# A change to a kernel

A Trainium2 kernel in raw Bass. Each change is traced through the code before it is run; then its result is given, and at the end why.

## The inputs

From the reference program:

~~~python
kernel_name = 'mk_perceiver_d1_seqx_r2_c8b27d'
~~~

The reference program's inputs, by name, type and shape:

~~~text
x: float32 [1, 512, 512]
ctx_1024: float32 [1, 8192, 512]
fside_BxSxS2_0: float32 [1, 512, 8192]
L0_xattn_Wq: float32 [512, 512]
L0_xattn_bq: float32 [512]
L0_xattn_Wk: float32 [512, 512]
L0_xattn_bk: float32 [512]
L0_xattn_Wv: float32 [512, 512]
L0_xattn_bv: float32 [512]
L0_xattn_beta_risk: float32 []
L0_xattn_beta_prio: float32 []
L0_xattn_beta_impl: float32 []
L0_attn_W_qkv: float32 [1536, 512]
L0_attn_b_qkv: float32 [1536]
L0_ffn_gate_w: float32 [8, 512]
L0_ffn_experts_gate_up: float32 [8, 1408, 512]
L0_ffn_experts_down: float32 [8, 512, 704]
L0_ffn_shared_gate_w: float32 [1408, 512]
L0_ffn_shared_up_w: float32 [1408, 512]
L0_ffn_shared_down_w: float32 [512, 1408]
L0_ffn_shared_expert_gate_w: float32 [1, 512]
~~~

## The kernel

This version passes the check below. Parts that the changes do not touch are left out, as marked.

~~~python
from contextlib import ExitStack
import concourse.bass as bass
from concourse import mybir
F32 = mybir.dt.float32
F32R = mybir.dt.float32r
ALU = mybir.AluOpType
ACT = mybir.ActivationFunctionType
AX_X = mybir.AxisListType.X
P = 128
D = 512
S = 512
T = 8192
KC = D // P
ST = S // P
CT = T // P
# ... lines 16 to 35 stand in the diff
        base = 16512
        def at(name, shape, dt, kb):
            return nc.alloc_sbuf_tensor_at(name, shape, dt, offset=base + int(kb * KB))
        def sem(name):
            return scope.enter_context(nc.semaphore(name))
        x = at("x", [P, ST, D], F32, 0)
        ident = at("ident", [P, P], F32, 8)
        ones = at("ones", [P, P], F32, 8.5)
        causal = at("causal", [P, P], F32, 9)
# ... lines 45 to 55 left out
        rinv = at("rinv", [P, ST], F32, 10.5)
        betas = at("betas", [P, 3], F32, 10.53125)
        lg = at("lg", [P, ST, E + 1], F32, 10.5625)
# ... lines 59 to 64 stand in the diff
        shift = at("shift", [P, S], F32, 30)
        ring1 = at("ring1", [P, U, 2, D], F32, 32)
        ring2 = at("ring2", [P, R2, 2, D], F32, 48)
# ... lines 68 to 71 left out
        p32 = at("p32", [P, 2, 2, S], F32, 32)
        p_hi = at("p_hi", [P, 2, 2, S], F32R, 40)
        p_lo = at("p_lo", [P, 2, 2, S], F32R, 64)
# ... lines 75 to 81 stand in the diff
        wk_lo = at("wk_lo", [P, KC, D], F32R, 100)
        wq = at("wq", [P, KC, D], F32, 116)
# ... lines 84 to 103 left out
        ln = at("ln", [P, ST, D], F32, 174)
# ... lines 105 to 109 left out
        kT = at("kT", [P, KC, S], F32, 20)
        v = at("v", [P, ST, D], F32, 32)
# ... lines 112 to 139 stand in the diff
        lnT_psum, lnT_ready = sem("lnT_psum"), sem("lnT_ready")
        wqhi_ready, wqlo_ready, wkhi_ready, wklo_ready = sem("wqhi_ready"), sem("wqlo_ready"), sem("wkhi_ready"), sem("wklo_ready")
        lnT_lo_ready, q_psum, q_ready, qlo_ready = sem("lnT_lo_ready"), sem("q_psum"), sem("q_ready"), sem("qlo_ready")
        qk_psum, qk_ready = sem("qk_psum"), sem("qk_ready")
        late_hi, late_lo, cT_lo_ready = sem("late_hi"), sem("late_lo"), sem("cT_lo_ready")
# ... lines 145 to 147 left out
        maxT_psum, diag_ready, maxb_psum, shift_ready = sem("maxT_psum"), sem("diag_ready"), sem("maxb_psum"), sem("shift_ready")
        shifted, exp_done, p_hi_ready, p_lo_ready, summed = sem("shifted"), sem("exp_done"), sem("p_hi_ready"), sem("p_lo_ready"), sem("summed")
        hi2_ready, lo2_ready, pv_done = sem("hi2_ready"), sem("lo2_ready"), sem("pv_done")
        sum_psum, cT_even, cT_odd, o_psum = sem("sum_psum"), sem("cT_even"), sem("cT_odd"), sem("o_psum")
        sum_read = sem("sum_read")
# ... lines 153 to 166 stand in the diff
            sp.dma_start(x[:, :, :], x_in.rearrange("(t p) d -> p t d", p=P)).then_inc(x_loaded, 16)
            sp.dma_start(wq[:, :, :], wq_in).then_inc(wq_loaded, 16)
            sp.dma_start(wk[:, :, :], wk_in).then_inc(wk_loaded, 16)
            for s in range(U):
                sp.dma_start(ring1[:, s, :, :], stream1[s]).then_inc(ring1_full[s], 16)
# ... lines 172 to 177 left out
            def refill2(first, last):
                with sp.Fori(first, last) as g:
                    for s in range(R2):
                        sp.wait_ge(lo2_ready, g * R2 + (s - R2 + 1))
                        sp.dma_start(ring2[:, s, :, :], ctx_in[g * R2 + s]).then_inc(ring2_full[s], 16)
            refill2(1, 4)
            sp.wait_ge(exp_done, 6)
            sp.dma_start(wqkv[:, :, :], wqkv_in).then_inc(wqkv_loaded, 16)
# ... lines 186 to 201 stand in the diff
            sp.wait_ge(out_stored, 16 * ST)
        @block.gpsimd
        def _(pool):
            steps = [0]
            def step(ins):
                steps[0] += 1
                ins.then_inc(pool_step, 1)
                pool.wait_ge(pool_step, steps[0])
            step(pool.memset(ident[:, :], 0.0))
            step(pool.affine_select(out=ident[:, :], in_=ident[:, :], compare_op=ALU.not_equal, fill=1.0,
                                    base=0, pattern=[[-1, P]], channel_multiplier=1))
            step(pool.memset(ones[:, :], 1.0))
            step(pool.memset(causal[:, :], 0.0))
            step(pool.affine_select(out=causal[:, :], in_=causal[:, :], compare_op=ALU.is_ge, fill=NEG,
                                    base=0, pattern=[[-1, P]], channel_multiplier=1))
            step(pool.memset(lower[:, :], 1.0))
            low = lower[:, :].rearrange("p (e j) -> p e j", j=E)
            pool.affine_select(out=low, in_=low, compare_op=ALU.is_gt, fill=0.0,
                               base=0, pattern=[[1, E], [-1, E]], channel_multiplier=0).then_inc(consts_ready, 1)
# ... lines 221 to 232 left out
            for k in range(KC):
                pool.wait_ge(late_hi, k + 1)
                pool.tensor_tensor(wqkv_lo[:, k, :], wqkv[:, k, :], wqkv_hi[:, k, :].bitcast(F32),
                                   ALU.subtract).then_inc(late_lo, 1)
            for k in range(0, KC, 2):
# ... lines 238 to 248 stand in the diff
            act.dma_start(betas[:, :], betas_in.to_broadcast([P, 3])).then_inc(small_loaded, 16)
            act.dma_start(gate[:, :, :], gate_in).then_inc(small_loaded, 16)
            act.dma_start(bv_b[:, :], bv_in.to_broadcast([P, D])).then_inc(small_loaded, 16)
# ... lines 252 to 254 left out
            def evacuate_lnT(n, i, st, to, bank):
                cut = slice(st * P, (st + 1) * P)
                act.wait_ge(lnT_psum, (n - 1) * ST + i + 1)
                turned = ps[:, bank + st, :].rearrange("p (k c) -> p k c", k=KC)
# ... lines 259 to 321 left out
            def evacuate_pT(n, i):
                w = (i + 1) * P
                act.wait_ge(pT_psum, n + 1)
                act.activation(pT[:, i, 0:w], ps[:, i, 0:w], ACT.Copy).then_inc(pT_ready, 1)
            for n, i in enumerate(DOWN):
                exponentials(n, i)
# ... lines 328 to 364 stand in the diff
            pe.sem_inc(pv_done, 2)
            pe.sem_inc(down_done, CREDIT)
            def turn_ln(n, i, st, src, bank):
                pe.wait_ge(ln_ready, (n - 1) * ST + i + 1)
                for k in range(KC):
                    mm = pe.transpose(ps[:, bank + st, k * P:(k + 1) * P], src[:, st, k * P:(k + 1) * P],
                                      ident[:, :])
                mm.then_inc(lnT_psum, 1)
            def product(bank, width, lhs, rhs, terms):
                for k in range(terms):
                    mm = pe.matmul(ps[:, bank, 0:width], lhs(k), rhs(k), start=(k == 0), stop=(k == terms - 1))
                return mm
            def split_product(bank, width, lhs, rhs, terms):
                for k in range(terms):
                    (lh, ll), (rh, rl) = lhs(k), rhs(k)
                    pe.matmul(ps[:, bank, 0:width], lh, rh, start=(k == 0), stop=False)
                    pe.matmul(ps[:, bank, 0:width], lh, rl, start=False, stop=False)
                    mm = pe.matmul(ps[:, bank, 0:width], ll, rh, start=False, stop=(k == terms - 1))
                return mm
            def both(hi, lo, k, a, b):
                return hi[:, k, a:b], lo[:, k, a:b]
# ... lines 386 to 493 left out
            def turn_probs(n, i):
                pe.wait_ge(probs_ready, n + 1)
                for k in range(i + 1):
                    mm = pe.transpose(ps[:, i, k * P:(k + 1) * P], probs[:, i, k * P:(k + 1) * P], ident[:, :])
# ... lines 498 to 506 left out
            for n, st in enumerate(DOWN):
                turn_ln(3, n, st, ln, 0)
            for n, st in enumerate(DOWN):
                pe.wait_ge(lnT_ready, 2 * ST + n + 1)
                for k in range(KC):
# ... lines 512 to 563 stand in the diff
            def step(ins):
                steps[0] += 1
                ins.then_inc(dve_step, 1)
                dve.wait_ge(dve_step, steps[0])
# ... lines 568 to 580 left out
            def low_lnT(n, i, st, hi, lo, bank):
                cut = slice(st * P, (st + 1) * P)
                dve.wait_ge(lnT_ready, (n - 1) * ST + i + 1)
                turned = ps[:, bank + st, :].rearrange("p (k c) -> p k c", k=KC)
# ... lines 585 to 713 left out
            ge = cmp_ge[:, :, :].rearrange("p t (e j) -> p t e j", j=E)
            dve.tensor_tensor(gt, other, own, ALU.is_gt)
            step(dve.tensor_tensor(ge, other, own, ALU.is_ge))
            step(dve.tensor_tensor(cmp_ge[:, :, :], cmp_ge[:, :, :],
# ... lines 718 to 772 stand in the diff
           L0_ffn_shared_down_w, L0_ffn_shared_expert_gate_w):
    import numpy as np
    import concourse.bacc as bacc
    from concourse.bass_utils import run_bass_kernel_spmd
    def rows(w):
        w = np.asarray(w)
        return w.reshape(w.shape[0] // P, P, w.shape[1]).transpose(1, 0, 2)
    def columns(b):
        return np.asarray(b).reshape(-1, P).T
    ctx = np.asarray(ctx_1024)[0].reshape(CT, P, KC, P)
# ... lines 783 to 795 stand in the diff
        "stream1": stream1,
        "ctx_in": ctx.reshape(CT // 2, 2, P, D).transpose(0, 2, 1, 3),
        "wq_in": rows(np.asarray(L0_xattn_Wq).T),
        "wk_in": rows(L0_xattn_Wk),
# ... lines 800 to 806 stand in the diff
        "betas_in": np.stack([np.asarray(L0_xattn_beta_risk), np.asarray(L0_xattn_beta_prio),
                              np.asarray(L0_xattn_beta_impl)]).reshape(1, 3),
    }
    given = {name: np.ascontiguousarray(a) for name, a in given.items()}
# ... lines 811 to 814 left out
    perceiver_layer(nc, out=result, **args)
    r = run_bass_kernel_spmd(nc, [given], core_ids=[0])
    return r.results[0]["result"].reshape(1, S, D)
~~~

## The check

Each version is built for the chip and then run in the instruction-level simulator with its race detector on. The run must end, and the outputs must be finite and agree with the reference within bounds. A version can fail by a data race, a semaphore race, a deadlock, NaN or inf, wrong values, a read of memory that it has not written, or a refusal by the build. The simulator fills memory that was never written with NaN and refuses most reads of bytes that still belong to an earlier tile. The race detector takes semaphore waits and drains, with what follows from them, as order. Queue order serves between TensorE's matmuls and transposes, except in the row-tile case below; on another engine it does not order a compute instruction's write after an earlier compute instruction's read, whatever the distance. It also counts as data races, when nothing orders them, two engines on one PSUM bank and 32-partition quadrant, reads included; two matmuls from different row tiles of one tiling mode into one bank and quadrant; and two Pool instructions in which different Q7 cores both read or both write the same 16 partitions, the cores being counted from each operand's start partition. A wait on an engine's compute instruction covers its earlier compute instructions. Most reads of SBUF or PSUM bytes last written under another tensor's name are refused, padding included.

## Change 1, to the kernel above

~~~diff
--- before.py
+++ after.py
@@ -16,20 +16,22 @@
 U = 4
 E = 8
 NI = 704
-GROUPS = E // 2 + 1
-GT = 2 * NI // P
-MIX = NI // P
-WB = 3 * (E // 2) + 1
+SH = 11
+ET = 6
+HALF = NI - (ET - 1) * P
+CAP = 256
+RAW = 6
+FAR = 1024.0
 EPS = 1e-5
 SCALE = float(D) ** -0.5
 NEG = -1.0e30
-WB_BANKS = (4, 6, 7)
-HL = 4
+HL = 3
 R2 = 4
 DOWN = tuple(reversed(range(ST)))
 SB = 4
-CREDIT = 4
-def perceiver_layer(nc, x_in, stream1, ctx_in, wq_in, wk_in, wv_in, wqkv_in, gate_in, ffn_in,
+CREDIT = 3
+def perceiver_layer(nc, x_in, stream1, ctx_in, wq_in, wk_in, wv_in, wqkv_in, gate_in, shared_in, full_in,
+                    half_up_in, half_down_in,
                     cols_in, bv_in, bqkv_in, betas_in, out):
     with ExitStack() as scope:
         KB = 1024
@@ -59,6 +61,9 @@
         ex = at("ex", [P, ST, E + 1], F32, 10.75)
         wn = at("wn", [P, ST, E + 1], F32, 11)
         rank = at("rank", [P, ST, E], F32, 11.25)
+        taken = at("taken", [P, ST, E], F32, 11.375)
+        zero16 = at("zero16", [P, P], mybir.dt.bfloat16, 11.5)
+        place = at("place", [P, ST, E + 1], F32, 11.75)
         qk_hi = at("qk_hi", [P, KC, S], F32R, 12)
         qk_lo = at("qk_lo", [P, KC, S], F32R, 20)
         runmax = at("runmax", [P, S], F32, 28)
@@ -75,7 +80,6 @@
         expsum = at("expsum", [P, 2, S], F32, 72)
         att = at("att", [P, CT, S], F32, 76)
         qb = at("qb", [P, S], F32, 204)
-        zero16 = at("zero16", [P, P], mybir.dt.bfloat16, 206)
         wq_hi = at("wq_hi", [P, KC, D], F32R, 76)
         wq_lo = at("wq_lo", [P, KC, D], F32R, 84)
         wk_hi = at("wk_hi", [P, KC, D], F32R, 92)
@@ -112,28 +116,45 @@
         probs = at("probs", [P, ST, S], F32, 40)
         pT = at("pT", [P, ST, S], F32, 48)
         bqkv_b = at("bqkv_b", [P, D], F32, 198)
-        raw = at("raw", [P, GT, 3, D], F32, 108)
         w_hi = at("w_hi", [P, HL, 3, D], F32R, 12)
-        w_lo = at("w_lo", [P, HL, 3, D], F32R, 36)
-        h_hi = at("h_hi", [P, 2, S], F32R, 60)
-        h_lo = at("h_lo", [P, 2, S], F32R, 64)
-        gated = at("gated", [P, 2, S], F32, 68)
-        hid32 = at("hid32", [P, 2, S], F32, 72)
-        ln3T = at("ln3T", [P, KC, S], F32, 60)
+        w_lo = at("w_lo", [P, HL, 3, D], F32R, 30)
+        h_hi = at("h_hi", [P, 2, S], F32R, 48)
+        h_lo = at("h_lo", [P, 2, S], F32R, 52)
+        gated = at("gated", [P, 2, S], F32, 56)
+        hid32 = at("hid32", [P, 2, S], F32, 60)
+        ln3T = at("ln3T", [P, KC, S], F32, 64)
+        raw = at("raw", [P, RAW, 3, D], F32, 72)
+        pick = at("pick", [P, E * ST, CAP], F32R, 108)
+        back = at("back", [P, 2, S], F32R, 140)
+        t_hi = at("t_hi", [P, ST, D], F32R, 144)
+        t_lo = at("t_lo", [P, ST, D], F32R, 152)
+        y32 = at("y32", [P, 2, D], F32, 160)
+        y_hi = at("y_hi", [P, 2, D], F32R, 164)
+        y_lo = at("y_lo", [P, 2, D], F32R, 168)
+        wb = at("wb", [P, S], F32, 172)
         l_hi = at("l_hi", [P, KC, S], F32R, 182)
         l_lo = at("l_lo", [P, KC, S], F32R, 190)
-        wb = at("wb", [P, WB, S], F32, 76)
-        wT_hi = at("wT_hi", [P, S], F32R, 102)
-        wT_lo = at("wT_lo", [P, S], F32R, 104)
-        sel = at("sel", [P, WB, P], F32R, 198)
-        cmp_gt = at("cmp_gt", [P, ST, E * E], F32, 72)
-        cmp_ge = at("cmp_ge", [P, ST, E * E], F32, 73)
+        xg_hi = at("xg_hi", [P, 2, KC, CAP], F32R, 182)
+        xg_lo = at("xg_lo", [P, 2, KC, CAP], F32R, 190)
+        sel = at("sel", [P, E + 1, P], F32R, 198)
+        before = at("before", [P, P], F32, 202.5)
+        pT_hi = at("pT_hi", [P, S], F32R, 203)
+        pT_lo = at("pT_lo", [P, S], F32R, 205)
+        cmp_gt = at("cmp_gt", [P, ST, E * E], F32, 64)
+        cmp_ge = at("cmp_ge", [P, ST, E * E], F32, 65)
+        up_half = at("up_half", [HALF, CAP], F32, 64)
+        w_parts = at("w_parts", [P, ST * E, 2], F32R, 66)
+        w_slot = at("w_slot", [P, E * 2], F32, 66.25)
+        most = at("most", [P, 1], F32, 66.375)
+        flag = at("flag", [P, 1], mybir.dt.int32, 66.4375)
+        slot_col = at("slot_col", [P, 2], F32, 66.5)
+        slot_row = at("slot_row", [P, CAP], F32, 67)
         ps = scope.enter_context(nc.psum_tensor("ps", [P, 8, 512], F32))
         x_loaded, wq_loaded, wk_loaded, small_loaded = sem("x_loaded"), sem("wq_loaded"), sem("wk_loaded"), sem("small_loaded")
         wv_loaded, wqkv_loaded, bqkv_loaded, out_stored = sem("wv_loaded"), sem("wqkv_loaded"), sem("bqkv_loaded"), sem("out_stored")
         ring1_full = [sem(f"ring1_full{s}") for s in range(U)]
         ring2_full = [sem(f"ring2_full{s}") for s in range(R2)]
-        raw_full = [sem(f"raw_full{s}") for s in range(GT)]
+        raw_full = [sem(f"raw_full{s}") for s in range(RAW)]
         pool_step, dve_step = sem("pool_step"), sem("dve_step")
         consts_ready = sem("consts_ready")
         var_ready, std_ready, ln_ready = sem("var_ready"), sem("std_ready"), sem("ln_ready")
@@ -153,14 +174,17 @@
         qkv_psum, qk2_ready, v_ready = sem("qkv_psum"), sem("qk2_ready"), sem("v_ready")
         sc_psum, nbias_ready, probs_ready, pT_psum, pT_ready, y_psum = sem("sc_psum"), sem("nbias_ready"), sem("probs_ready"), sem("pT_psum"), sem("pT_ready"), sem("y_psum")
         split3_ready, logit_psum, logit_ready, gexp_ready, wn_ready = sem("split3_ready"), sem("logit_psum"), sem("logit_ready"), sem("gexp_ready"), sem("wn_ready")
-        wT_psum, wT_ready, wb_psum, wb_even, wb_odd = sem("wT_psum"), sem("wT_ready"), sem("wb_psum"), sem("wb_even"), sem("wb_odd")
+        taken_ready, place_psum, place_ready, turned_psum, turned_ready = sem("taken_ready"), sem("place_psum"), sem("place_ready"), sem("turned_psum"), sem("turned_ready")
+        iota_ready, flag_ready, wb_psum, wb_ready = sem("iota_ready"), sem("flag_ready"), sem("wb_psum"), sem("wb_ready")
+        t_hi_ready, t_lo_ready, pick_ready = sem("t_hi_ready"), sem("t_lo_ready"), sem("pick_ready")
+        gather_hi_psum, gather_lo_psum, xg_hi_ready, xg_lo_ready = sem("gather_hi_psum"), sem("gather_lo_psum"), sem("xg_hi_ready"), sem("xg_lo_ready")
+        w_slot_psum, w_slot_ready, place_b_psum, back_ready = sem("w_slot_psum"), sem("w_slot_ready"), sem("place_b_psum"), sem("back_ready")
+        y32_ready, y_hi_ready, y_lo_ready, scatter_psum, added = sem("y32_ready"), sem("y_hi_ready"), sem("y_lo_ready"), sem("scatter_psum"), sem("added")
         whi_ready, wlo_ready, g_psum, u_psum = sem("whi_ready"), sem("wlo_ready"), sem("g_psum"), sem("u_psum")
         silu_done, prod_done, hid_done, hhi_ready, h_ready, down_done = sem("silu_done"), sem("prod_done"), sem("hid_done"), sem("hhi_ready"), sem("h_ready"), sem("down_done")
         y_ready = sem("y_ready")
-        def split_reuse(j):
-            return 3 if j < 3 else 7 if j == 3 else HL
-        def pair_reuse(j):
-            return 1 if j == 0 else 3 if j == 1 else 2
+        def first_tile(e):
+            return e * ET + SH
         block = scope.enter_context(nc.Block())
         @block.sync
         def _(sp):
@@ -186,16 +210,26 @@
             sp.wait_ge(exp_done, 8)
             sp.dma_start(wv[:, :, :], wv_in).then_inc(wv_loaded, 16)
             refill2(4, CT // 2 // R2)
-            sp.wait_ge(o_psum, ST)
-            for j in (8, 9, 10):
-                sp.dma_start(raw[:, j, :, :], ffn_in[j]).then_inc(raw_full[j], 16)
-            sp.wait_ge(qkv_psum, ST + 2 * KC)
-            for j in range(8):
-                sp.dma_start(raw[:, j, :, :], ffn_in[j]).then_inc(raw_full[j], 16)
-            with sp.Fori(1, GROUPS) as g:
-                for j in range(GT):
-                    sp.wait_ge(wlo_ready, g * GT + (j - GT + 1))
-                    sp.dma_start(raw[:, j, :, :], ffn_in[g * GT + j]).then_inc(raw_full[j], 16)
+            sp.wait_ge(late_lo, KC + 2)
+            sp.wait_ge(sum_psum, 1)
+            for n in range(SH):
+                if n >= RAW:
+                    sp.wait_ge(wlo_ready, n - RAW + 1)
+                sp.dma_start(raw[:, n % RAW, :, :], shared_in[n]).then_inc(raw_full[n % RAW], 16)
+            def experts(number):
+                with sp.Fori(0, E) as e:
+                    for j in range(ET):
+                        slot = (SH + j) % RAW
+                        sp.wait_ge(wlo_ready, e * ET + (first_tile(number * E) + j - RAW + 1))
+                        if j < ET - 1:
+                            sp.dma_start(raw[:, slot, :, :], full_in[e * (ET - 1) + j]).then_inc(raw_full[slot], 16)
+                        else:
+                            sp.dma_start(raw[:, slot, 0, :], half_up_in[e]).then_inc(raw_full[slot], 16)
+                            sp.dma_start(raw[0:HALF, slot, 1, :], half_down_in[e]).then_inc(raw_full[slot], 16)
+            experts(0)
+            sp.wait_ge(flag_ready, 1)
+            with sp.If(sp.value_load(flag[0:1, 0:1], min_val=0, max_val=1) > 0):
+                experts(1)
             for st in range(ST):
                 sp.wait_ge(y_ready, st + 1)
                 sp.dma_start(out[st * P:(st + 1) * P, :], x[:, st, :]).then_inc(out_stored, 16)
@@ -238,11 +272,33 @@
                 pool.wait_ge(late_hi, KC + k // 2 + 1)
                 pool.tensor_tensor(wv_lo[:, k:k + 2, :], wv[:, k:k + 2, :], wv_hi[:, k:k + 2, :].bitcast(F32),
                                    ALU.subtract).then_inc(late_lo, 1)
-            with pool.Fori(0, GROUPS) as g:
-                for j in range(GT):
-                    pool.wait_ge(whi_ready, g * GT + (j + 1))
-                    pool.tensor_tensor(w_lo[:, j % HL, :, :], raw[:, j, :, :], w_hi[:, j % HL, :, :].bitcast(F32),
-                                       ALU.subtract).then_inc(wlo_ready, 1)
+            pool.wait_ge(logit_psum, 1)
+            pool.iota(slot_row[:, :], pattern=[[1, CAP]], base=0, channel_multiplier=0,
+                      allow_small_or_imprecise_dtypes=True).then_inc(iota_ready, 1)
+            pool.iota(slot_col[:, :], pattern=[[P, 2]], base=0, channel_multiplier=1,
+                      allow_small_or_imprecise_dtypes=True).then_inc(iota_ready, 1)
+            def low_parts(n, slot, w_slot_):
+                pool.wait_ge(whi_ready, n + 1)
+                pool.tensor_tensor(w_lo[:, w_slot_, :, :], raw[:, slot, :, :], w_hi[:, w_slot_, :, :].bitcast(F32),
+                                   ALU.subtract).then_inc(wlo_ready, 1)
+            def experts(number):
+                with pool.Fori(0, E) as e:
+                    for j in range(ET):
+                        if j < ET - 1:
+                            low_parts(e * ET + (first_tile(number * E) + j), (SH + j) % RAW, (SH + j) % HL)
+                            continue
+                        slot, w = (SH + j) % RAW, (SH + j) % HL
+                        pool.wait_ge(whi_ready, e * ET + (first_tile(number * E) + j + 1))
+                        pool.tensor_tensor(w_lo[:, w, 0, :], raw[:, slot, 0, :], w_hi[:, w, 0, :].bitcast(F32),
+                                           ALU.subtract)
+                        pool.tensor_tensor(w_lo[0:HALF, w, 1, :], raw[0:HALF, slot, 1, :],
+                                           w_hi[0:HALF, w, 1, :].bitcast(F32), ALU.subtract).then_inc(wlo_ready, 1)
+            for n in range(SH):
+                low_parts(n, n % RAW, n % HL)
+            experts(0)
+            pool.wait_ge(flag_ready, 1)
+            with pool.If(pool.value_load(flag[0:1, 0:1], min_val=0, max_val=1) > 0):
+                experts(1)
         @block.scalar
         def _(act):
             act.dma_start(cols[:, 0:16], cols_in).then_inc(small_loaded, 16)
@@ -328,37 +384,94 @@
                 if n >= 1:
                     evacuate_pT(n - 1, DOWN[n - 1])
             evacuate_pT(ST - 1, DOWN[ST - 1])
-            def high_parts(g, j):
-                act.wait_ge(down_done, g * GT + (j - split_reuse(j) + 1 + CREDIT))
-                act.wait_ge(raw_full[j], g * 16 + 16)
-                act.activation(w_hi[:, j % HL, :, :], raw[:, j, :, :], ACT.Copy).then_inc(whi_ready, 1)
-            def silu(g, j):
-                act.wait_ge(g_psum, g * GT + (j + 1))
-                act.wait_ge(prod_done, g * GT + (j - pair_reuse(j) + 1 + CREDIT))
-                act.activation(gated[:, j % 2, :], ps[:, j % 2, :], ACT.Silu).then_inc(silu_done, 1)
-            def group(g, last):
-                for j in range(GT):
-                    silu(g, j)
-                    if j + 2 < GT:
-                        high_parts(g, j + 2)
-                    elif not last:
-                        high_parts(g + 1, j + 2 - GT)
+            def high_parts(n, k, fill, half=False):
+                slot, w = k % RAW, k % HL
+                act.wait_ge(down_done, n + (1 - HL + CREDIT))
+                act.wait_ge(raw_full[slot], fill)
+                if half:
+                    act.activation(w_hi[:, w, 0, :], raw[:, slot, 0, :], ACT.Copy)
+                    act.activation(w_hi[0:HALF, w, 1, :], raw[0:HALF, slot, 1, :], ACT.Copy).then_inc(whi_ready, 1)
+                else:
+                    act.activation(w_hi[:, w, :, :], raw[:, slot, :, :], ACT.Copy).then_inc(whi_ready, 1)
+            def shared_high(n):
+                if n < SH:
+                    high_parts(n, n, 16 * (n // RAW + 1))
+            def expert_high(e, j):
+                e, j = e + j // ET, j % ET
+                shared = len([n for n in range(SH) if n % RAW == (SH + j) % RAW])
+                half = j == ET - 1
+                high_parts(e * ET + (SH + j), SH + j, (e * 32 + (shared * 16 + 32)) if half else (e * 16 + (shared * 16 + 16)), half)
+            def silu(n, k, width, half=False):
+                act.wait_ge(g_psum, n + 1)
+                act.wait_ge(prod_done, n + (1 - 2 + CREDIT))
+                p = k % 2
+                if half:
+                    act.activation(up_half[:, :], ps[HALF:2 * HALF, p, 0:width], ACT.Copy)
+                    act.activation(gated[0:HALF, p, 0:width], ps[0:HALF, p, 0:width], ACT.Silu).then_inc(silu_done, 1)
+                else:
+                    act.activation(gated[:, p, 0:width], ps[:, p, 0:width], ACT.Silu).then_inc(silu_done, 1)
+            def gathered(e, slot, banks):
+                act.wait_ge(gather_hi_psum, e + 1)
+                act.activation(xg_hi[:, slot, :, :].rearrange("p k c -> p (k c)"),
+                               ps[:, banks:banks + 2, :].rearrange("p a b -> p (a b)"), ACT.Copy).then_inc(xg_hi_ready, 1)
+            def weigh(e, index):
+                act.wait_ge(down_done, e * ET + (SH + ET + CREDIT))
+                act.wait_ge(w_slot_ready, index)
+                for s in range(2):
+                    col = w_slot[:, bass.ds(e_local(e, index) * 2 + s, 1)]
+                    act.activation(y32[:, s, :], ps[:, 2 + s, :], ACT.Copy, scale=col).then_inc(y32_ready, 1)
+                act.wait_ge(y32_ready, e * 2 + 2)
+                act.activation(y_hi[:, :, :], y32[:, :, :], ACT.Copy).then_inc(y_hi_ready, 1)
+            def e_local(e, index):
+                return e - (index - 1) * E
+            def expert(e, slot, index, first=False, last=False):
+                k = SH + slot * ET
+                for j in range(ET):
+                    if j == 0 and not first:
+                        weigh(e - 1, index)
+                    silu(e * ET + (SH + j), k + j, CAP, j == ET - 1)
+                    if not (last and j + 2 >= ET):
+                        expert_high(e, j + 2)
+                    if j == 2 and not last:
+                        gathered(e + 1, 1 - slot, 4)
+                if last:
+                    weigh(e, index)
+            def experts(number):
+                base = number * E
+                gathered(base, 0, 0)
+                if number:
+                    expert_high(base, 0)
+                    expert_high(base, 1)
+                expert(base, 0, number + 1, first=True)
+                expert(base + 1, 1, number + 1)
+                with act.Fori(1, E // 2 - 1) as h:
+                    for slot in range(2):
+                        expert(h * 2 + (base + slot), slot, number + 1)
+                expert(base + E - 2, 0, number + 1)
+                expert(base + E - 1, 1, number + 1, last=True)
             for n, st in enumerate(DOWN):
                 root(3, n, st)
             act.wait_ge(y_psum, ST)
-            high_parts(0, 0)
+            shared_high(0)
             for n, st in enumerate(DOWN):
                 evacuate_lnT(3, n, st, ln3T, 0)
-            high_parts(0, 1)
+            shared_high(1)
             act.wait_ge(logit_ready, 1)
             act.activation(ex[:, :, 0:E], lg[:, :, 0:E], ACT.Exp).then_inc(gexp_ready, 1)
             act.activation(ex[:, :, E], lg[:, :, E], ACT.Exp, scale=-1.0).then_inc(gexp_ready, 1)
-            for m in range(0, WB, 2):
-                act.wait_ge(wb_psum, m + 1)
-                act.activation(wb[:, m, :], ps[:, WB_BANKS[m % 3], :], ACT.Copy).then_inc(wb_even, 1)
-            with act.Fori(0, GROUPS - 1) as g:
-                group(g, False)
-            group(GROUPS - 1, True)
+            act.activation(t_hi[:, :, :], ln[:, :, :], ACT.Copy).then_inc(t_hi_ready, 1)
+            act.wait_ge(wb_psum, 1)
+            act.activation(wb[:, :], ps[:, 7, :], ACT.Copy).then_inc(wb_ready, 1)
+            for n in range(SH):
+                silu(n, n, S)
+                if n + 2 < SH:
+                    shared_high(n + 2)
+                else:
+                    expert_high(0, n + 2 - SH)
+            experts(0)
+            act.wait_ge(flag_ready, 1)
+            with act.If(act.value_load(flag[0:1, 0:1], min_val=0, max_val=1) > 0):
+                experts(1)
         @block.tensor
         def _(pe):
             pe.sem_inc(s_psum, 2)
@@ -512,52 +625,149 @@
                     mm = pe.matmul(ps[:, 4, 16 * st:16 * st + E + 1], ln3T[:, k, st * P:(st + 1) * P], gate[:, k, :],
                                    start=(k == 0), stop=(k == KC - 1))
             mm.then_inc(logit_psum, 1)
-            def up(g, j):
-                n = g * GT
-                pe.wait_ge(whi_ready, n + (j + 1))
-                pe.wait_ge(wlo_ready, n + (j + 1))
-                pe.wait_ge(prod_done, n + (j - pair_reuse(j) + 1 + CREDIT))
-                for part, bank, done in ((0, j % 2, g_psum), (1, 2 + j % 2, u_psum)):
-                    for k in range(KC):
-                        hi, lo = (w[:, j % HL, part, k * P:(k + 1) * P] for w in (w_hi, w_lo))
-                        pe.matmul(ps[:, bank, :], hi, l_hi[:, k, :], start=(k == 0), stop=False)
-                        pe.matmul(ps[:, bank, :], hi, l_lo[:, k, :], start=False, stop=False)
-                        mm = pe.matmul(ps[:, bank, :], lo, l_hi[:, k, :], start=False, stop=(k == KC - 1))
-                    mm.then_inc(done, 1)
-            def down(g, j):
-                pe.wait_ge(h_ready, g * GT + (j + 1))
+            def wait_split(n):
+                pe.wait_ge(whi_ready, n + 1)
+                pe.wait_ge(wlo_ready, n + 1)
+                pe.wait_ge(prod_done, n + (1 - 2 + CREDIT))
+            def up_shared(n):
+                wait_split(n)
+                for part, bank, done in ((0, n % 2, g_psum), (1, 2 + n % 2, u_psum)):
+                    split_product(bank, S, lambda k: tuple(w[:, n % HL, part, k * P:(k + 1) * P] for w in (w_hi, w_lo)),
+                                  lambda k: both(l_hi, l_lo, k, 0, S), KC).then_inc(done, 1)
+            def down_shared(n):
+                pe.wait_ge(h_ready, n + 1)
                 for st in range(ST):
-                    hi, lo = (h[:, j % 2, st * P:(st + 1) * P] for h in (h_hi, h_lo))
+                    hi, lo = (h[:, n % 2, st * P:(st + 1) * P] for h in (h_hi, h_lo))
                     for a, b in ((hi, w_hi), (hi, w_lo), (lo, w_hi)):
-                        mm = pe.matmul(ps[:, 4 + st, :], a, b[:, j % HL, 2, :], start=False, stop=False,
+                        mm = pe.matmul(ps[:, 4 + st, :], a, b[:, n % HL, 2, :], start=False, stop=(n == SH - 1),
                                        skip_group_check=True)
                 mm.then_inc(down_done, 1)
+            def up(e, j, slot):
+                n, k = e * ET + (SH + j), SH + slot * ET + j
+                wait_split(n)
+                for part in range(1 if j == ET - 1 else 2):
+                    out_ = ps[:, k % 2, part * CAP:(part + 1) * CAP]
+                    for c in range(KC):
+                        hi, lo = (w[:, k % HL, part, c * P:(c + 1) * P] for w in (w_hi, w_lo))
+                        pe.matmul(out_, hi, xg_hi[:, slot, c, :], start=(c == 0), stop=False)
+                        pe.matmul(out_, hi, xg_lo[:, slot, c, :], start=False, stop=False)
+                        mm = pe.matmul(out_, lo, xg_hi[:, slot, c, :], start=False, stop=(c == KC - 1))
+                mm.then_inc(g_psum, 1)
+            def down(e, j, slot):
+                n, k = e * ET + (SH + j), SH + slot * ET + j
+                rows_ = HALF if j == ET - 1 else P
+                part = 1 if j == ET - 1 else 2
+                pe.wait_ge(h_ready, n + 1)
+                for s in range(2):
+                    hi, lo = (h[0:rows_, k % 2, s * P:(s + 1) * P] for h in (h_hi, h_lo))
+                    for t, (a, b) in enumerate(((hi, w_hi), (hi, w_lo), (lo, w_hi))):
+                        mm = pe.matmul(ps[:, 2 + s, :], a, b[0:rows_, k % HL, part, :], start=(j == 0 and t == 0),
+                                       stop=(j == ET - 1 and t == 2))
+                mm.then_inc(down_done, 1)
+            def gather(e, e_pick, banks):
+                for part, bank, done in ((t_hi, banks, gather_hi_psum), (t_lo, banks + 2, gather_lo_psum)):
+                    for k in range(KC):
+                        for st in range(ST):
+                            mm = pe.matmul(ps[:, bank + k // 2, (k % 2) * CAP:(k % 2 + 1) * CAP],
+                                           part[:, st, k * P:(k + 1) * P],
+                                           pick[:, bass.ds(e_pick * ST + st, 1), :].rearrange("p a c -> p (a c)"),
+                                           start=(st == 0), stop=(st == ST - 1))
+                    mm.then_inc(done, 1)
+            def spread_place(e_row):
+                pe.matmul(ps[:, 4, :], sel_of(e_row), pT_hi[0:E + 1, :], start=True, stop=True).then_inc(place_b_psum, 1)
+            def scatter(e):
+                pe.wait_ge(back_ready, e + 1)
+                pe.wait_ge(y_hi_ready, e + 1)
+                pe.wait_ge(y_lo_ready, e + 1)
+                for st in range(ST):
+                    for s in range(2):
+                        for part in (y_hi, y_lo):
+                            mm = pe.matmul(ps[:, 4 + st, :], back[:, s, st * P:(st + 1) * P], part[:, s, :],
+                                           start=(s == 0 and part is y_hi), stop=(s == 1 and part is y_lo))
+                    mm.then_inc(scatter_psum, 1)
+            def turn_places(number):
+                pe.wait_ge(place_ready, number + 1)
+                for st in range(ST):
+                    mm = pe.matmul(ps[0:E + 1, 6, st * P:(st + 1) * P], place[:, st, :], ident[:, :],
+                                   start=True, stop=True)
+                mm.then_inc(turned_psum, 1)
+            def weights_to_slots():
+                for e in range(E):
+                    for s in range(2):
+                        c = (2 * e + s) * 2
+                        for st in range(ST):
+                            mm = pe.matmul(ps[:, 4, c:c + 2], pick[:, e * ST + st, s * P:(s + 1) * P],
+                                           w_parts[:, st * E + e, :], start=(st == 0), stop=(st == ST - 1))
+                mm.then_inc(w_slot_psum, 1)
+            def expert(e, local, slot, first=False, last=False):
+                pe.wait_ge(xg_hi_ready, e + 1)
+                pe.wait_ge(xg_lo_ready, e + 1)
+                if not first:
+                    spread_place(local - 1)
+                up(e, 0, slot)
+                up(e, 1, slot)
+                if first:
+                    pe.wait_ge(added, (e + 1) * ST)
+                    weights_to_slots()
+                else:
+                    scatter(e - 1)
+                    pe.wait_ge(y32_ready, e * 2)
+                down(e, 0, slot)
+                up(e, 2, slot)
+                down(e, 1, slot)
+                if not last:
+                    if first:
+                        pe.wait_ge(w_slot_ready, e // E + 1)
+                    pe.wait_ge(added, (e + 1) * ST)
+                    gather(e + 1, local + 1, 4)
+                for j in range(3, ET):
+                    up(e, j, slot)
+                    down(e, j - 1, slot)
+                down(e, ET - 1, slot)
+                if last:
+                    spread_place(local)
+                    scatter(e)
+            def sel_of(e):
+                return sel[0:E + 1, e, :] if isinstance(e, int) else \
+                    sel[0:E + 1, bass.ds(e, 1), :].rearrange("p a c -> p (a c)")
+            def experts(number):
+                base = number * E
+                pe.wait_ge(pick_ready, number + 1)
+                gather(base, 0, 0)
+                expert(base, 0, 0, first=True)
+                expert(base + 1, 1, 1)
+                with pe.Fori(1, E // 2 - 1) as h:
+                    for slot in range(2):
+                        expert(h * 2 + (base + slot), h * 2 + slot, slot)
+                expert(base + E - 2, E - 2, 0)
+                expert(base + E - 1, E - 1, 1, last=True)
             pe.wait_ge(split3_ready, KC)
-            up(0, 0)
-            pe.wait_ge(wn_ready, 1)
-            for st in range(ST):
-                mm = pe.matmul(ps[0:E + 1, 5, st * P:(st + 1) * P], wn[:, st, :], ident[:, :], start=True, stop=True)
-            mm.then_inc(wT_psum, 1)
-            pe.wait_ge(wT_ready, 1)
-            for m in range(WB):
-                if m >= 3:
-                    pe.wait_ge(*((wb_odd, (m - 3) // 2 + 1) if m % 2 == 0 else (wb_even, (m - 3) // 2 + 1)))
-                bank = ps[:, WB_BANKS[m % 3], :]
-                pe.matmul(bank, sel[0:E + 1, m, :], wT_hi[0:E + 1, :], start=True, stop=False)
-                pe.matmul(bank, sel[0:E + 1, m, :], wT_lo[0:E + 1, :], start=False, stop=True).then_inc(wb_psum, 1)
-            pe.wait_ge(wb_even, (WB + 1) // 2)
-            pe.wait_ge(wb_odd, WB // 2)
+            up_shared(0)
+            pe.wait_ge(taken_ready, 1)
+            for st in range(ST):
+                for q in range(st + 1):
+                    pe.matmul(ps[:, 5, st * E:(st + 1) * E], before[:, :] if q == st else ones[:, :], taken[:, q, :],
+                              start=(q == 0), stop=(q == st))
+            for q in range(ST):
+                mm = pe.matmul(ps[:, 5, ST * E:(ST + 1) * E], ones[:, :], taken[:, q, :],
+                               start=(q == 0), stop=(q == ST - 1))
+            mm.then_inc(place_psum, 1)
+            turn_places(0)
+            pe.wait_ge(turned_ready, 1)
+            pe.matmul(ps[:, 7, :], sel[0:E + 1, E, :], pT_hi[0:E + 1, :], start=True, stop=False)
+            pe.matmul(ps[:, 7, :], sel[0:E + 1, E, :], pT_lo[0:E + 1, :], start=False, stop=True).then_inc(wb_psum, 1)
+            pe.wait_ge(wb_ready, 1)
             open_sums()
-            def group(g, last):
-                for j in range(GT):
-                    if j + 1 < GT:
-                        up(g, j + 1)
-                    elif not last:
-                        up(g + 1, 0)
-                    down(g, j)
-            with pe.Fori(0, GROUPS - 1) as g:
-                group(g, False)
-            group(GROUPS - 1, True)
+            for n in range(SH):
+                if n + 1 < SH:
+                    up_shared(n + 1)
+                down_shared(n)
+            pe.wait_ge(prod_done, SH + CREDIT)
+            experts(0)
+            pe.wait_ge(flag_ready, 1)
+            with pe.If(pe.value_load(flag[0:1, 0:1], min_val=0, max_val=1) > 0):
+                turn_places(1)
+                experts(1)
         @block.vector
         def _(dve):
             steps = [0]
@@ -718,55 +928,131 @@
                                    lower[:, :].unsqueeze(1).to_broadcast([P, ST, E * E]), ALU.mult))
             step(dve.tensor_tensor(cmp_gt[:, :, :], cmp_gt[:, :, :], cmp_ge[:, :, :], ALU.max))
             step(dve.tensor_reduce(rank[:, :, :], gt, AX_X, ALU.add))
+            dve.tensor_scalar(before[:, :], causal[:, :], -1.0, None, ALU.is_lt)
+            step(dve.tensor_scalar(taken[:, :, :], rank[:, :, :], 2.0, None, ALU.is_lt))
+            dve.sem_inc(taken_ready, 1)
             dve.wait_ge(gexp_ready, 2)
             step(dve.tensor_reduce(rowsum[:, :], ex[:, :, 0:E], AX_X, ALU.add))
             step(dve.reciprocal(rinv[:, :], rowsum[:, :]))
-            dve.tensor_scalar(ex[:, :, E], ex[:, :, E], 1.0, None, ALU.add)
-            step(dve.scalar_tensor_tensor(out=wn[:, :, 0:E], in0=rank[:, :, :], scalar=2.0, in1=ex[:, :, 0:E],
-                                          op0=ALU.is_lt, op1=ALU.mult))
-            dve.reciprocal(wn[:, :, E], ex[:, :, E])
-            step(dve.tensor_tensor(wn[:, :, 0:E], wn[:, :, 0:E], rinv[:, :].unsqueeze(2).to_broadcast([P, ST, E]),
+            step(dve.tensor_scalar(ex[:, :, E], ex[:, :, E], 1.0, None, ALU.add))
+            dve.wait_ge(place_psum, 1)
+            step(dve.scalar_tensor_tensor(out=place[:, :, 0:E], in0=ps[:, 5, 0:ST * E].rearrange("p (t e) -> p t e", e=E),
+                                          scalar=FAR, in1=taken[:, :, :], op0=ALU.subtract, op1=ALU.mult))
+            dve.reciprocal(place[:, :, E], ex[:, :, E])
+            step(dve.tensor_scalar(place[:, :, 0:E], place[:, :, 0:E], FAR, None, ALU.add))
+            dve.sem_inc(place_ready, 1)
+            for e in range(E + 1):
+                ins = dve.tensor_copy(sel[0:E + 1, e, :], ident[0:E + 1, e:e + 1].to_broadcast([E + 1, P]))
+            step(ins)
+            def turned_places(number):
+                dve.wait_ge(turned_psum, number + 1)
+                step(dve.tensor_copy(pT_hi[0:E + 1, :], ps[0:E + 1, 6, :]))
+                dve.tensor_tensor(pT_lo[0:E + 1, :], ps[0:E + 1, 6, :], pT_hi[0:E + 1, :].bitcast(F32),
+                                  ALU.subtract).then_inc(turned_ready, 1)
+            turned_places(0)
+            step(dve.tensor_reduce(most[:, :], ps[:, 5, ST * E:(ST + 1) * E], AX_X, ALU.max))
+            dve.tensor_scalar(flag[:, :], most[:, :], float(CAP), None, ALU.is_gt).then_inc(flag_ready, 1)
+            step(dve.tensor_tensor(wn[:, :, 0:E], ex[:, :, 0:E], rinv[:, :].unsqueeze(2).to_broadcast([P, ST, E]),
                                    ALU.mult))
-            dve.sem_inc(wn_ready, 1)
-            unit = ident[0:E + 1, 0:E + 1]
-            pairs = sel[0:E + 1, 0:WB - 1, :].rearrange("p (g a) c -> p g a c", a=3)
-            for par in range(2):
-                col = unit[:, par:E:2].unsqueeze(2)
-                dve.tensor_copy(pairs[:, :, 2 * par, :], col.to_broadcast([E + 1, E // 2, P]))
-                ins = dve.tensor_copy(pairs[:, :, 1, par * 64:par * 64 + 64], col.to_broadcast([E + 1, E // 2, 64]))
-            step(dve.tensor_copy(sel[0:E + 1, WB - 1, :], unit[:, E:E + 1].to_broadcast([E + 1, P])))
-            dve.wait_ge(wT_psum, 1)
-            step(dve.tensor_copy(wT_hi[0:E + 1, :], ps[0:E + 1, 5, :]))
-            dve.tensor_tensor(wT_lo[0:E + 1, :], ps[0:E + 1, 5, :], wT_hi[0:E + 1, :].bitcast(F32),
-                              ALU.subtract).then_inc(wT_ready, 1)
-            for m in range(1, WB, 2):
-                dve.wait_ge(wb_psum, m + 1)
-                dve.tensor_copy(wb[:, m, :], ps[:, WB_BANKS[m % 3], :]).then_inc(wb_odd, 1)
-            dve.wait_ge(wb_even, (WB + 1) // 2)
-            dve.wait_ge(wb_odd, WB // 2)
-            def hidden(g, j, weight):
-                n = g * GT
-                dve.wait_ge(silu_done, n + (j + 1))
-                dve.wait_ge(u_psum, n + (j + 1))
-                dve.wait_ge(down_done, n + (j - pair_reuse(j) + 1 + CREDIT))
-                dve.tensor_tensor(hid32[:, j % 2, :], gated[:, j % 2, :], ps[:, 2 + j % 2, :],
-                                  ALU.mult).then_inc(prod_done, 1)
-                dve.wait_ge(prod_done, n + (j + 1 + CREDIT))
-                dve.tensor_tensor(hid32[:, j % 2, :], hid32[:, j % 2, :], weight, ALU.mult).then_inc(hid_done, 1)
-                dve.wait_ge(hid_done, n + (j + 1))
-                dve.tensor_copy(h_hi[:, j % 2, :], hid32[:, j % 2, :]).then_inc(hhi_ready, 1)
-                dve.wait_ge(hhi_ready, n + (j + 1))
-                dve.tensor_tensor(h_lo[:, j % 2, :], hid32[:, j % 2, :], h_hi[:, j % 2, :].bitcast(F32),
+            flat = wn[:, :, 0:E]
+            parts = w_parts[:, :, :].rearrange("p (t e) c -> p t e c", e=E)
+            step(dve.tensor_copy(parts[:, :, :, 0], flat))
+            step(dve.tensor_tensor(parts[:, :, :, 1], flat, parts[:, :, :, 0].bitcast(F32), ALU.subtract))
+            dve.wait_ge(wb_ready, 1)
+            dve.wait_ge(iota_ready, 2)
+            def picks(c):
+                e, st = c // ST, c % ST
+                return dve.tensor_scalar(pick[:, c, :], slot_row[:, :], place[:, st, e:e + 1], None, ALU.is_equal)
+            def hidden(n, k, up_rows_, width, rows_, weight=None):
+                p = k % 2
+                dve.wait_ge(silu_done, n + 1)
+                if weight is not None:
+                    dve.wait_ge(u_psum, n + 1)
+                dve.wait_ge(down_done, n + (1 - 2 + CREDIT))
+                h = hid32[0:rows_, p, 0:width]
+                dve.tensor_tensor(h, gated[0:rows_, p, 0:width], up_rows_, ALU.mult).then_inc(prod_done, 1)
+                dve.wait_ge(prod_done, n + (1 + CREDIT))
+                if weight is not None:
+                    step(dve.tensor_tensor(h, h, weight, ALU.mult))
+                dve.tensor_copy(h_hi[0:rows_, p, 0:width], h).then_inc(hhi_ready, 1)
+                dve.wait_ge(hhi_ready, n + 1)
+                dve.tensor_tensor(h_lo[0:rows_, p, 0:width], h, h_hi[0:rows_, p, 0:width].bitcast(F32),
                                   ALU.subtract).then_inc(h_ready, 1)
-            with dve.Fori(0, GROUPS - 1) as g:
-                for j in range(GT):
-                    kind = 0 if j < MIX else 1 if j == MIX else 2
-                    hidden(g, j, wb[:, g * 3 + kind, :])
-            for j in range(GT):
-                hidden(GROUPS - 1, j, wb[:, WB - 1, :])
-            dve.wait_ge(down_done, GROUPS * GT + CREDIT)
-            for st in range(ST):
-                dve.tensor_tensor(x[:, st, :], x[:, st, :], ps[:, 4 + st, :], ALU.add).then_inc(y_ready, 1)
+            for n in range(SH):
+                hidden(n, n, ps[:, 2 + n % 2, :], S, P, wb[:, :])
+                for c in range(3 * n, min(3 * n + 3, E * ST)):
+                    last_pick = picks(c)
+                if n == 0:
+                    dve.wait_ge(t_hi_ready, 1)
+                    dve.tensor_tensor(t_lo[:, :, :], ln[:, :, :], t_hi[:, :, :].bitcast(F32),
+                                      ALU.subtract).then_inc(t_lo_ready, 1)
+            last_pick.then_inc(pick_ready, 1)
+            dve.wait_ge(pick_ready, 1)
+            def gathered(e, slot, banks):
+                dve.wait_ge(gather_lo_psum, e + 1)
+                dve.tensor_copy(xg_lo[:, slot, :, :].rearrange("p k c -> p (k c)"),
+                                ps[:, banks + 2:banks + 4, :].rearrange("p a b -> p (a b)")).then_inc(xg_lo_ready, 1)
+            def way_back(e):
+                dve.wait_ge(place_b_psum, e + 1)
+                for s in range(2):
+                    ins = dve.tensor_scalar(back[:, s, :], ps[:, 4, :], slot_col[:, s:s + 1], None, ALU.is_equal)
+                ins.then_inc(back_ready, 1)
+            def low_output(e):
+                dve.wait_ge(y_hi_ready, e + 1)
+                dve.tensor_tensor(y_lo[:, :, :], y32[:, :, :], y_hi[:, :, :].bitcast(F32),
+                                  ALU.subtract).then_inc(y_lo_ready, 1)
+            def add_output(e):
+                for st in range(ST):
+                    dve.wait_ge(scatter_psum, e * ST + (st + 1))
+                    dve.wait_ge(added, e * ST + (st + 1))
+                    dve.tensor_tensor(x[:, st, :], x[:, st, :], ps[:, 4 + st, :], ALU.add).then_inc(added, 1)
+            def expert(e, slot, first=False, last=False):
+                k = SH + slot * ET
+                if not first:
+                    way_back(e - 1)
+                    low_output(e - 1)
+                for j in range(ET):
+                    p, rows_ = (k + j) % 2, HALF if j == ET - 1 else P
+                    u = up_half[:, :] if j == ET - 1 else ps[:, p, CAP:2 * CAP]
+                    hidden(e * ET + (SH + j), k + j, u, CAP, rows_)
+                    if j == 1:
+                        if first:
+                            dve.wait_ge(w_slot_psum, e // E + 1)
+                            pairs = ps[:, 4, 0:4 * E].rearrange("p (c t) -> p c t", t=2)
+                            dve.tensor_reduce(w_slot[:, :], pairs, AX_X, ALU.add).then_inc(w_slot_ready, 1)
+                        else:
+                            add_output(e - 1)
+                    if j == 2 and not last:
+                        gathered(e + 1, 1 - slot, 4)
+                if last:
+                    way_back(e)
+                    low_output(e)
+                    add_output(e)
+            def experts(number):
+                base = number * E
+                gathered(base, 0, 0)
+                expert(base, 0, first=True)
+                expert(base + 1, 1)
+                with dve.Fori(1, E // 2 - 1) as h:
+                    for slot in range(2):
+                        expert(h * 2 + (base + slot), slot)
+                expert(base + E - 2, 0)
+                expert(base + E - 1, 1, last=True)
+                dve.wait_ge(added, (base + E + 1) * ST)
+            dve.wait_ge(down_done, SH + CREDIT)
+            for st in range(ST):
+                dve.tensor_tensor(x[:, st, :], x[:, st, :], ps[:, 4 + st, :], ALU.add).then_inc(added, 1)
+            experts(0)
+            with dve.If(dve.value_load(flag[0:1, 0:1], min_val=0, max_val=1) > 0):
+                step(dve.tensor_scalar(place[:, :, 0:E], place[:, :, 0:E], -float(CAP), None, ALU.add))
+                dve.sem_inc(place_ready, 1)
+                turned_places(1)
+                for c in range(E * ST):
+                    last_pick = picks(c)
+                last_pick.then_inc(pick_ready, 1)
+                dve.wait_ge(pick_ready, 2)
+                experts(1)
+            dve.sem_inc(y_ready, ST)
 def kernel(x, ctx_1024, fside_BxSxS2_0, L0_xattn_Wq, L0_xattn_bq, L0_xattn_Wk, L0_xattn_bk, L0_xattn_Wv, L0_xattn_bv,
            L0_xattn_beta_risk, L0_xattn_beta_prio, L0_xattn_beta_impl, L0_attn_W_qkv, L0_attn_b_qkv, L0_ffn_gate_w,
            L0_ffn_experts_gate_up, L0_ffn_experts_down, L0_ffn_shared_gate_w, L0_ffn_shared_up_w,
@@ -783,13 +1069,14 @@
     fside = np.asarray(fside_BxSxS2_0)[0]
     stream1 = np.stack([ctx.transpose(0, 3, 2, 1).reshape(CT, P, D), fside.T.reshape(CT, P, S)], axis=2)
     gu = np.asarray(L0_ffn_experts_gate_up)
-    gate_rows = np.concatenate([gu[:, :NI].reshape(-1, D), np.asarray(L0_ffn_shared_gate_w)])
-    up_rows = np.concatenate([gu[:, NI:].reshape(-1, D), np.asarray(L0_ffn_shared_up_w)])
-    down_rows = np.concatenate([np.asarray(L0_ffn_experts_down).transpose(0, 2, 1).reshape(-1, D),
-                                np.asarray(L0_ffn_shared_down_w).T])
-    tiles = GROUPS * GT
-    def turned(w):
-        return w.reshape(tiles, P, KC, P).transpose(0, 3, 2, 1).reshape(tiles, P, D)
+    dn = np.asarray(L0_ffn_experts_down).transpose(0, 2, 1)
+    whole = (ET - 1) * P
+    def turned(w, n=P):
+        t = w.reshape(-1, n, KC, P)
+        return t.transpose(0, 3, 2, 1).reshape(t.shape[0], P, KC * n)
+    def tiles(gate_rows, up_rows, down_rows):
+        return np.stack([turned(gate_rows), turned(up_rows), down_rows.reshape(-1, P, D)], axis=2)
+    half_up = np.concatenate([gu[:, whole:NI], gu[:, NI + whole:]], axis=1)
     b_qkv = np.asarray(L0_attn_b_qkv)
     given = {
         "x_in": np.asarray(x)[0],
@@ -800,7 +1087,11 @@
         "wv_in": rows(np.asarray(L0_xattn_Wv).T),
         "wqkv_in": rows(np.asarray(L0_attn_W_qkv).T),
         "gate_in": rows(np.concatenate([np.asarray(L0_ffn_gate_w), np.asarray(L0_ffn_shared_expert_gate_w)]).T),
-        "ffn_in": np.stack([turned(gate_rows), turned(up_rows), down_rows.reshape(tiles, P, D)], axis=2),
+        "shared_in": tiles(np.asarray(L0_ffn_shared_gate_w), np.asarray(L0_ffn_shared_up_w),
+                           np.asarray(L0_ffn_shared_down_w).T),
+        "full_in": tiles(gu[:, :whole], gu[:, NI:NI + whole], dn[:, :whole]),
+        "half_up_in": turned(half_up),
+        "half_down_in": dn[:, whole:],
         "cols_in": np.concatenate([columns(L0_xattn_bq), columns(L0_xattn_bk), columns(b_qkv[:2 * D])], axis=1),
         "bv_in": np.asarray(L0_xattn_bv).reshape(1, D),
         "bqkv_in": b_qkv[2 * D:].reshape(1, D),
~~~

### Trace

1. Hunks, in order.
   - Constants: HL 4 to 3, CREDIT 3, SH 11, ET 6, HALF 704-640=64, CAP 256, RAW 6.
   - SBUF map: `taken`, `zero16`, `place` at 11.375 to 11.9. The FFN area is re-laid: `w_hi` 12, `w_lo` 30, `h_*` 48, `gated` 56, `hid32` 60, `ln3T` 64, `raw` 72, `pick` 108, `t_*`, `y*`, `xg_*` over `l_*`, `sel` 198, `pT_*` 203. Small tensors lie over `ln3T` at 64 to 68.
   - Semaphores: place, turned, gather, scatter and flag sets; `wT_*` and `wb_even`/`wb_odd` go.
   - SP: shared tiles, expert tiles, conditional second pass. Pool: iotas and low parts. ACT: high parts, silu, gathered, weigh.
   - PE: shared tiles in banks 0 to 7, place counts in bank 5, turned places in bank 6, `wb` in bank 7, then `open_sums()`, experts.
   - DVE: `taken`, `place`, `most`, `flag`, picks, hidden, output adds. Host: new tilings.

2. Space. `pT_lo` ends at 207 KiB: 16512 + 207*1024 = 228480 bytes, against 229376 per partition. `w_hi` is 3*3*2 = 18 KiB (12 to 30), `w_lo` 30 to 48, `raw` 36 KiB (72 to 108), `pick` 32 KiB (108 to 140). `zero16` takes 256 B from 11.5 to 11.75, and `place` takes 144 B from 11.75, ending below 12. It fits.

3. Do slots and rings agree? Expert tile n = e*6+11+j and k = 11+slot*6+j agree modulo 6, so modulo 2 and 3 as well. `high_parts` waits down_done >= n-2+3; tile n-3 finished gives n-2+3. Tile 0 needs 1 of 3 credits, tile 11 needs 12, tile 58 needs 59. Raw fills: expert j=0 is slot 5, which has one shared fill, so e=0 waits 32. For j=5 the slot is 4, with two shared fills: 32+32 = 64, then 32 more per expert. SP issues two DMAs there, and ACT waits for both. Consistent.

4. Half tile. `turned(half_up)` packs 64 gate and 64 up rows, so `up` writes gate to partitions 0 to 63 and up to 64 to 127 of bank k%2. ACT copies partitions 64 to 127 into `up_half`, and silu_done follows on the later instruction. DVE reads `up_half` after silu_done n+1. The rewrite of `up_half` one expert later follows prod_done n-1+CREDIT. Closed.

5. Expert banks. Does `down(e, 0)` overwrite banks 2,3 before ACT has read y of e-1? `pe.wait_ge(y32_ready, e * 2)` covers both copies. `gather(e+1)` into 4 to 7 waits added >= (e+1)*4; after the shared adds and experts 0 to e-1 the count is 4+4e, exactly that. `spread_place` into bank 4 follows xg_hi_ready e+1. `scatter` follows back_ready and, through the top of `expert`, xg_lo_ready. For e=0 the slot weights in bank 4 are read before w_slot_ready, which PE waits for before gathering. Closed for e=0, 3 and 7.

6. Deadlock. In expert e, PE runs up0, up1, scatter(e-1), down0, up2, down1, gather(e+1), up3. ACT runs weigh(e-1), silu0, high2, silu1, high3 (needs down0), silu2, high4 (needs down1), gathered. DVE runs way_back, low_output, hidden0, hidden1, add_output, hidden2 (needs down0), gathered. Each wait names something earlier in the other queues; no cycle.

7. The small tensors over `ln3T`. Pool writes `slot_row` (67 to 68, inside `ln3T[:, 1, :]`) after `pool.wait_ge(logit_psum, 1)`, which covers PE's reads. The split that raises split3_ready is in left-out lines. If it reads `ln3T` on DVE, logit_psum would not cover it. That cannot be decided from the print.

8. Bank 5 before the sums open. PE writes the counts, including `ps[:, 5, ST * E:(ST + 1) * E]`, then place_psum 1. DVE reads columns 0 to 31 for `place`, stepped, before place_ready; PE waits for that in `turn_places(0)`. So the first read is ordered.

9. The second read of bank 5 is `step(dve.tensor_reduce(most[:, :], ps[:, 5, ST * E:(ST + 1) * E], AX_X, ALU.max))`. It comes after `turned_places(0)`, whose last instruction carries `.then_inc(turned_ready, 1)`. What does PE wait for after it? PE passes `pe.wait_ge(turned_ready, 1)`, runs two matmuls into bank 7 with wb_psum, passes `pe.wait_ge(wb_ready, 1)` and calls `open_sums()`.

10. Can wb_ready carry the reduce? ACT raises it after `act.wait_ge(wb_psum, 1)`. ACT's waits before that are gexp_ready's predecessors and wb_psum; none depends on a DVE instruction after turned_ready. Among the DVE signals behind the reduce are flag_ready, first waited on by PE after `experts(0)`, and prod_done 4, waited on in `up_shared(2)`, and h_ready 1, waited on in `down_shared(0)`, both after `open_sums()`. Nothing on PE between turned_ready and `open_sums()` orders the reduce.

11. Does `open_sums()` touch bank 5? Its body is left out. `down_shared` uses `ps[:, 4 + st, :]` with `start=False` from its first matmul, for st 0 to 3, so banks 4 to 7 must be opened by something, and this call stands directly before the loop. The Trainium skill's PSUM page states that such a matmul adds wherever the has_written bit is set, and the counts left these bits set in bank 5. So the opener has to write bank 5 over all partitions. The removed code had its last DVE read of bank 5 in the `wT_lo` instruction, which carried wT_ready; the new `most` read falls after its counterpart signal.

12. The consequence: a DVE read and a TensorE write of bank 5, same quadrants, unordered. The same page calls two engines on one bank and quadrant a collision, and names the address as irrelevant. Timing probably lets the reduce finish during the `wb` round trip, so values would look right, but the detector goes by order.

13. Remaining: the `flag` load on DVE follows stepped instructions after the write. `y_ready` rises by 4 after `added` has been waited for. The second pass subtracts 256 from place, which covers counts up to 512. Host shapes match `full_in` 40 tiles and `shared_in` 11.

14. Weighing. The bank 5 pair exists on every schedule, because no wait chain joins it. The `ln3T`/iota pair is a possible second race resting on unseen lines. No build refusal, deadlock or wrong count was found. The forecast is a data race in PSUM bank 5 between `tensor_reduce` into `most` and the writes of `open_sums()`.

Verdict before the run: it fails with a data race (chance of passing: 12 in 100).

### Result

The version was refused by the build.

~~~text
AssertionError: a register-held lhsT / LDWEIGHTS address is not supported with float32r operands
  line 766, in _: experts(0)
  line 741, in experts: expert(h * 2 + (base + slot), h * 2 + slot, slot)
  line 706, in expert: spread_place(local - 1)
  line 677, in spread_place: pe.matmul(ps[:, 4, :], sel_of(e_row), pT_hi[0:E + 1, :], start=True, stop=True).then_inc(place_b_psum, 1)
~~~

## Trying a fix

The build refuses a matmul whose stationary operand is float32r and has its address in a register. In `spread_place`, `sel_of(e_row)` is that operand, and `sel` is F32R. The trace through `expert(h * 2 + (base + slot), h * 2 + slot, slot)` gives it `local - 1`, which depends on the `pe.Fori` index `h`, so the `bass.ds` branch is taken. The change set this off with its loop over four middle experts. A repair that keeps this stationary operand float32r must give it a static address: a Python loop on TensorE alone keeps operands, dtypes and semaphore counts. `gather` uses its register-held `pick` slice as the moving operand, and becomes static too. Steps 9 to 12 hold a separate race, mended by waiting for `flag_ready` before `open_sums()`. Step 7 is likely another: only DVE can raise `split3_ready`, so Pool waits for it as well.

~~~diff
--- before.py
+++ after.py
@@ -274,4 +274,5 @@
                                    ALU.subtract).then_inc(late_lo, 1)
             pool.wait_ge(logit_psum, 1)
+            pool.wait_ge(split3_ready, KC)
             pool.iota(slot_row[:, :], pattern=[[1, CAP]], base=0, channel_multiplier=0,
                       allow_small_or_imprecise_dtypes=True).then_inc(iota_ready, 1)
@@ -737,5 +738,5 @@
                 expert(base, 0, 0, first=True)
                 expert(base + 1, 1, 1)
-                with pe.Fori(1, E // 2 - 1) as h:
+                for h in range(1, E // 2 - 1):
                     for slot in range(2):
                         expert(h * 2 + (base + slot), h * 2 + slot, slot)
@@ -758,4 +759,5 @@
             pe.matmul(ps[:, 7, :], sel[0:E + 1, E, :], pT_lo[0:E + 1, :], start=False, stop=True).then_inc(wb_psum, 1)
             pe.wait_ge(wb_ready, 1)
+            pe.wait_ge(flag_ready, 1)
             open_sums()
             for n in range(SH):
~~~

With `h` equal to 1 and 2, `local - 1` runs over the integers 1 to 4, so every selector address is static and both passes keep the same counts. The two added waits name signals that DVE raises without needing `open_sums()` or the iotas, so they close no cycle. The larger TensorE program is a small risk. Later blocks were perhaps never built, and the reuse of `att` by `raw` rests on left-out lines, so a hidden refusal or race remains quite possible. Chance of passing: 50 in 100.

The patched version passed the check.

The run confirms that static selector addresses cure the refusal; it was not made on a chip. TensorE gives up its `Fori` over the middle experts, in both passes. No run tested the two added waits alone. "only DVE can raise `split3_ready`" is a guess: the raising line is left out, as are parts of the ACT and Pool blocks. That wait may add more order than needed.

## Why change 1 failed

The rule comes from the build's message: it ties the refusal to the stationary operand and to float32r together. Before the change, the selector matmuls took `sel[0:E + 1, m, :]` with `m` from a Python `range`, so each address was fixed when the kernel was built. The first two experts and the last two, whose `local` is a Python int, are not refused either.

On a chip. The build refuses this version, so no program exists and nothing reaches a chip.

The trace in hindsight. No step tested the operands of `spread_place`. Step 5 names it only for its bank order, and step 14 then says "No build refusal, deadlock or wrong count was found", without having asked whether a `bass.ds` index is allowed on a float32r lhsT.

The `isinstance(e, int)` branch in `sel_of`, `F32R` in the declaration of `sel`, and the `Fori` call with `h * 2 + slot` were all printed. They show a register-held float32r stationary operand; that the build refuses one is a rule learned from the message.

The race of steps 9 to 12 was not run by itself, since the refusal comes first. The patched version adds `pe.wait_ge(flag_ready, 1)` before `open_sums()`, and that orders the `most` read before the sums open. The suspicion was likely sound, but the body of `open_sums()` is left out, so its write to bank 5 is inferred. Step 7's open question is met by `pool.wait_ge(split3_ready, KC)`, without a run that shows whether the wait was needed. The deciding counts in steps 2, 3 and 5 hold on a recount.

To carry over. When a change moves matmuls into a `Fori` loop, list which operand of each matmul takes an index from the loop variable. A float32r lhsT needs an address fixed at build time; where the trip count is small, a Python `range` on TensorE alone supplies it and leaves the semaphore counts as they were.
